# A change to a kernel

A Trainium2 kernel in raw Bass. Each change is traced through the code before it is run; then its result is given, and at the end why.

## The inputs

From the reference program:

~~~python
kernel_name = 'mk_xattn_ffn_d1_seqx_r4_17b2b6'
~~~

The reference program's inputs, by name, type and shape:

~~~text
x: float32 [1, 2048, 256]
ctx_1024: float32 [1, 1601, 256]
L0_xattn_w1: float32 [256, 1024]
L0_xattn_b1: float32 [1024]
L0_xattn_w2: float32 [1024, 256]
L0_xattn_b2: float32 [256]
L0_xattn_g1: float32 [256]
L0_xattn_beta1: float32 [256]
L0_xattn_g2: float32 [256]
L0_xattn_beta2: float32 [256]
L0_xattn_g3: float32 [256]
L0_xattn_beta3: float32 [256]
L0_ffn_wg: float32 [8, 256]
L0_ffn_w1: float32 [8, 512, 256]
L0_ffn_w3: float32 [8, 512, 256]
L0_ffn_w2: float32 [8, 256, 512]
~~~

## The kernel

This version passes the check below. Parts that the changes do not touch are left out, as marked.

~~~python
import numpy as np
import concourse.bass as bass
from concourse import mybir
from contextlib import ExitStack
F32, F16, U32, I32 = mybir.dt.float32, mybir.dt.float16, mybir.dt.uint32, mybir.dt.int32
ALU = mybir.AluOpType
ACT = mybir.ActivationFunctionType
X = mybir.AxisListType.X
P = 128
S, D = 2048, 256
L = 1601
DFF = 1024
NE, NI = 8, 512
TOP = 2
NT = S // P
# ... lines 16 to 20 left out
CH = 4 * P
TB = 4
NB = NT // TB
def full_tiles(blocks):
    return -(-(blocks * TB * TOP * P - NE * (P - 1)) // P)
PHASES = ((NB - 2, 0, full_tiles(NB - 2)),
          (NB - 1, full_tiles(NB - 2), full_tiles(NB - 1)),
          (NB, full_tiles(NB - 1), (TOP * S + NE * (P - 1)) // P))
EPS = 1e-5
# ... lines 30 to 40 stand in the diff
SPARE = 4
def xattn_ffn_moe(nc, x, z, zT, w1, w2, wgT, we, b1, rows, out):
    with ExitStack() as ctx:
        def sb(name, shape, dt=F32):
            return ctx.enter_context(nc.sbuf_tensor(name, shape, dt))
# ... lines 46 to 52 stand in the diff
        tri = sb("tri", [P, P], F16)
        ones = sb("ones", [P, P], F16)
# ... lines 55 to 62 left out
        jot = sb("jot", [P, NJ])
# ... lines 64 to 82 left out
        xin = sb("xin", [P, 2, TB, D])
# ... lines 84 to 90 left out
        ph = probT[:].rearrange("p s a t c -> p (s a t c)")
        prow = prob[:].bitcast(F16)
        ROW = 3328
        TURNS = ((0, 1024), (1024, 2048), (2048, ROW))
        def row_cols(q, a, c):
            at, w = c * 2 * CH + a * (CH if c < 3 else P), CW[c]
            return prow[:, q, at:at + w]
        def prob_t(q, a, m, r):
            c, k = m // 4, m % 4
            at = q * 2 * NT * P + c * 2 * CH + a * (CH if c < 3 else P) + k * P
            return ph[:r, at:at + P]
        def ybT(u, a, k):
            if u >= 3:
                at = a * 2 * NT * P + ROW + k * 2 * P
# ... lines 105 to 113 left out
        ys = y[:, RING:2 * RING, :]
        qst = sb("qst", [P, 2, D])
# ... lines 116 to 139 left out
        topf = sb("topf", [P, TB, TOP])
        dl = sb("dl", [P, TB])
# ... lines 142 to 150 stand in the diff
        taken = sb("taken", [P, NE])
        more = sb("more", [P, NE])
        skip = sb("skip", [P, NE])
        def inside(buf, at, shape, dt=F32):
            n = int(np.prod(shape[1:]))
# ... lines 156 to 162 stand in the diff
        oh = inside(u, 96, [P, TOP, TB, NE])
        slot = inside(u, 160, [P, TB, NE])
        prod = inside(u, 192, [P, TB, NE])
        jump = inside(u, 224, [P, NJ, NE - 1])
        used = inside(nrm, 0, [P, NE, NT])
        upto = inside(nrm, 128, [P, NE, NE])
# ... lines 169 to 177 stand in the diff
        psT = ps[4:6]
        psO = ps[6:8]
        psQ = ps[2:4]
        acc = ps[4:8]
        p16 = probT[:, 1].rearrange("p a t c -> p (a t c)").rearrange("p (s a c) -> p s a c", s=4, a=2)
        names = """vec_in b1_in x_pair x_in0 x_in1 x_in2 x_in3 consts fill_made z_in0 z_in1 z_in2 z_in3 stage_in0 stage_in1 st_hi st_lo
            l0_stat l0_agg l0_var l0_rstd l0_nrm l0_vhi l0_vlo l0_tr l0_hi l0_lo
            s_scores s_exp s_lo s_pv s_rinv s_u s_stat s_agg s_var s_rstd s_nrm s_gam s_y
            c_scores c_cmax c_nmax c_bias c_exp c_lo c_t00 c_t01 c_t02 c_t10 c_t11 c_t12 c_pv c_rsum c_rinv c_u c_stat c_agg c_var
# ... lines 187 to 195 stand in the diff
        def slot_of(q, n, r=P):
            return stage[:r, q, :n] if q < 2 else prob[:r, 1, (q - 2) * PW:(q - 2) * PW + n]
# ... lines 198 to 229 left out
        def wait(eng, name, n):
            eng.wait_ge(sm[name], n)
# ... lines 232 to 280 left out
        def rest_load(sp, m):
# ... lines 282 to 290 left out
            place, name, _ = rest_place(m)
# ... lines 292 to 297 left out
        def rest_lo(dve, m):
            piece = expert_piece(rest[m])
            wait(dve, "st_hi", G_FF + m + 1)
            nc.vector.scalar_tensor_tensor(piece[3], rest_place(m)[0], piece[4], piece[2], ALU.mult,
                                           ALU.subtract).then_inc(sm["st_lo"], 1)
# ... lines 303 to 337 left out
        SELF_PIECES.update({s: 1 for s in range(33, NG)})
        assert sum(SELF_PIECES.values()) == N_SELF
# ... lines 340 to 346 stand in the diff
        def q_cols(t):
            if t < 2:
                return psQ[t][:, P:P + D]
            return psT[0][:, :D] if t == 2 else psO[t % 2][:, D:]
        def psU(f):
            return ps[(f + 1) % 3]
        def spare(n):
            return 2 - 2 * (n % 2)
        def h_bank(j, half):
            return ps[3] if j < NB - 1 else ps[spare(H_AT) + half]
        def lg_cols(j):
            return ps[3][:, P:P + TB * NE] if j < NB - 1 else ps[spare(LOGITS_AT)][:, :TB * NE]
        def rk_cols(j):
# ... lines 360 to 365 stand in the diff
            return psT[s % 2][:, D:].bitcast(F16)
        block = ctx.enter_context(nc.Block())
        def store_x1(sp, j):
            wait(sp, "n_x1", j + 1)
            sp.dma_start(out[j * TB * P:(j + 1) * TB * P, :].rearrange("(m p) d -> p m d", p=P),
                         y[:, j * TB:(j + 1) * TB, :]).then_inc(sm["x1_out"], 16)
        def store_h(sp, j):
            wait(sp, "m_hlo", j + 1)
            sp.dma_start(hrow[j * TB * P:(j + 1) * TB * P, :].rearrange("(m p) c -> p m c", p=P),
                         hs.rearrange("p m a d -> p m (a d)")).then_inc(sm["h_out"], 16)
        @block.sync
        def _(sp):
# ... lines 378 to 386 left out
                load_y(b * TB, (b + 1) * TB, f"x_in{b}")
            for g in range(SLOTS):
# ... lines 389 to 397 stand in the diff
                sp.dma_start(out[rows_, :], zero.bitcast(F32)).then_inc(sm["fill_out"], 16)
            for g in range(SLOTS, N_SELF):
                self_load(sp, g)
            def turn(t, p):
                a, b = TURNS[p]
                q = t % 2
                sp.wait_ge(sm["c_lo"], C_CH * t + (p + 1 if p < 2 else C_CH))
                if t > 1:
                    sp.wait_ge(sm["c_pv"], t - 1)
# ... lines 407 to 417 left out
            for i in range(NT - 1):
# ... lines 419 to 434 left out
                        for m in range(6):
                            rest_load(sp, m)
# ... lines 437 to 453 stand in the diff
                    wait(sp, "e_down", n - RING + 1)
                wait(sp, "e_alo", n + 1)
                sp.dma_start_transpose(actT[:, s].rearrange("p a k c -> p (a k) c"),
# ... lines 457 to 464 stand in the diff
            store_h(sp, 2)
# ... lines 466 to 485 stand in the diff
        def _(pool):
            g = nc.gpsimd
            inc = lambda r: r.then_inc(sm["consts"], 1)
# ... lines 489 to 496 left out
            wait(pool, "consts", 8)
# ... lines 498 to 509 left out
            def l0_vlo(b):
                wait(pool, "l0_vhi", b + 1)
                g.tensor_tensor(yvl[:, b * TB:(b + 1) * TB, :], y[:, b * TB:(b + 1) * TB, :],
                                yvh[:, b * TB:(b + 1) * TB, :D], ALU.subtract).then_inc(sm["l0_vlo"], 1)
# ... lines 514 to 518 left out
            iota = lambda o, pat, base=0, mult=0: inc(g.iota(o, pattern=pat, base=base, channel_multiplier=mult,
                                                             allow_small_or_imprecise_dtypes=True))
            inc(g.affine_select(out=tri[:], in_=tri[:], compare_op=ALU.is_gt, fill=0.0, base=0,
                                pattern=[[1, P]], channel_multiplier=-1))
            iota(iota8[:], [[1, NE]])
            iota(ebase[:], [[BL * P, NE]])
            iota(cuts[:], [[P, NT]])
# ... lines 526 to 535 stand in the diff
                return vec[:, row, :].unsqueeze(1).broadcast_to([P, n, D])
            def ln_rstd(pre, i, q):
                pool.wait_ge(sm[pre + "var"], i + 1)
                g.tensor_tensor(rstd[:, q, :], veps[:, q, :], expo[:, 0:1], ALU.pow).then_inc(sm[pre + "rstd"], 1)
            def ln_affine(pre, i, q, row):
                pool.wait_ge(sm[pre + "rstd"], i + 1)
                g.tensor_scalar(nrm[:, q, :], u[:, q, :], mv[:, q, 0:1], rstd[:, q, :], ALU.subtract,
                                ALU.mult).then_inc(sm[pre + "nrm"], 1)
                pool.wait_ge(sm[pre + "nrm"], i + 1)
                g.tensor_tensor(nrm[:, q, :], nrm[:, q, :], vec[:, row, :], ALU.mult).then_inc(sm[pre + "gam"], 1)
                pool.wait_ge(sm[pre + "gam"], i + 1)
                g.tensor_tensor(y[:, i, :], nrm[:, q, :], vec[:, row + 1, :], ALU.add).then_inc(sm[pre + "y"], 1)
# ... lines 548 to 550 left out
            def s_affine(j):
                b = y[:, j * TB:(j + 1) * TB, :]
                wait(pool, "s_nrm", TB * (j + 1))
                g.tensor_tensor(b, b, bc(0), ALU.mult).then_inc(sm["s_gam"], 1)
                wait(pool, "s_gam", j + 1)
                g.tensor_tensor(b, b, bc(1), ALU.add).then_inc(sm["s_y"], 1)
            wait(pool, "vec_in", 16)
            for s in range(NG):
# ... lines 559 to 562 left out
                    l0_vlo(L0_VLO[s])
                if s in S_ROWS:
# ... lines 565 to 571 stand in the diff
                return y[:, j * TB:(j + 1) * TB, :]
            def x_beta(j):
                wait(pool, f"x2_in{j % 2}", 16 * (j // 2 + 1))
                g.tensor_tensor(xin[:, j % 2], xin[:, j % 2], bc(1), ALU.add).then_inc(sm["f_xb"], 1)
            def y_b2(j):
                wait(pool, "f_ytr", j + 1 if j < 3 else len(UNITS))
                g.tensor_tensor(blk(j), blk(j), bc(4), ALU.add).then_inc(sm["n_yb"], 1)
# ... lines 579 to 581 left out
            def out_norm(j):
                rstd_of("n_", j)
                wait(pool, "n_rstd", j + 1)
                for m in range(TB):
                    g.tensor_scalar(blk(j)[:, m, :], blk(j)[:, m, :], mv4[:, m, 0:1], rstd4[:, m:m + 1],
                                    ALU.subtract, ALU.mult).then_inc(sm["n_nrm"], 1)
                wait(pool, "n_nrm", TB * (j + 1))
                g.tensor_tensor(blk(j), blk(j), bc(0), ALU.mult).then_inc(sm["n_gam"], 1)
                wait(pool, "n_gam", j + 1)
                wait(pool, "f_xb", j + 1)
                g.tensor_tensor(blk(j), blk(j), xin[:, j % 2], ALU.add).then_inc(sm["n_x1"], 1)
            def h_norm(j):
                rstd_of("m_", j)
                wait(pool, "m_rstd", j + 1)
                if j:
                    wait(pool, "r_logit", j)
# ... lines 598 to 611 stand in the diff
                if i - 3 in FIRST and i != NT - 1:
                    h_norm(FIRST[i - 3])
# ... lines 614 to 616 left out
                    out_norm(FIRST[i - 1])
                if i in FIRST:
# ... lines 619 to 631 stand in the diff
                return PHASES[p][0] * TB * P if p < 2 else S + SPARE * P
            def gather(n):
                if n >= RING:
                    wait(pool, "e_xtr", n - RING + 1)
# ... lines 636 to 644 stand in the diff
                if n in (1, 2) or n == PHASES[p][1] > 0:
                    wait(pool, f"e_add{1 - n % 2}", 16 * ((n - 1) // 2 + 1))
                elif n:
                    done = pool.value_load(before[0:1, n:n + 1], min_val=16, max_val=16 * NJ)
                    pool.wait_ge(sm[f"e_add{1 - n % 2}"], done)
                    if n == NJ - 1:
                        pool.wait_ge(sm[f"e_add{n % 2}"], done)
                    g.tensor_tensor(gap[:, n:n + 1], expo[:, 0:1], expo[:, 0:1], ALU.mult)
# ... lines 653 to 681 stand in the diff
            a = nc.scalar
            def copy(o, i):
                return a.activation(o, i, ACT.Copy)
            def l0_his(b):
                for k in range(KD):
                    wait(act_, "l0_tr", KD * b + k + 1)
                    copy(yT[:, 0, k, b * TB:(b + 1) * TB, :],
                         ps[2 + k][:].rearrange("p (m t) -> p m t", m=TB)).then_inc(sm["l0_hi"], 1)
                copy(yvh[:, b * TB:(b + 1) * TB, :D], y[:, b * TB:(b + 1) * TB, :]).then_inc(sm["l0_vhi"], 1)
            def c_exps(t, c):
                q, w = t % 2, CW[c]
                act_.wait_ge(sm["c_bias"], t + 1)
# ... lines 694 to 696 left out
            def q_hi(t):
                act_.wait_ge(sm["c_qtr"], t + 1)
                copy(qT[:, t % 2, 0, :, :], q_cols(t).rearrange("p (k t) -> p k t", k=KD)).then_inc(sm["c_qhi"], 1)
            def s_exps(s):
                w = width_of(GROUPS[s][1])
                wait(act_, "s_scores", s + 1)
                a.activation(p16[:, s % 4, 0, :w], ps[s % 2][:, :w], ACT.Exp, bias=shift[:], scale=SM).then_inc(sm["s_exp"], 1)
                a.activation(ps[s % 2][:, :w], ps[s % 2][:, :w], ACT.Exp, bias=shift[:], scale=SM).then_inc(sm["s_exp"], 1)
            l0_his(0)
            wait(act_, "consts", 11)
            for s in range(NG):
                s_exps(s)
                if s in L0_TRANS:
                    l0_his(L0_TRANS[s])
# ... lines 711 to 717 stand in the diff
                c_exps(0, c)
            q_hi(2)
            split_step(split_hi, act_, 0)
            wait(act_, "st_lo", N_SELF)
            def c_step(i):
                for c in range(C_CH):
# ... lines 724 to 729 left out
            def y_hi(u):
                wait(act_, "f_ytr", u + 1)
                for k in range(KD):
                    copy(ybT(u, 0, k)[:, cols(u)], psY(u, k)).then_inc(sm["f_yhi"], 1)
            def relu(u, f):
                n, w = u * KF + f, UNITS[u][2] * P
                wait(act_, "f_up", n + 1)
                if f >= 4:
                    wait(act_, "f_dn", (KF - 1) * u + f - 3)
                elif u == 4:
                    wait(act_, "f_down", NT - 2)
                a.activation(hidT[:, 0, n % 4, :w], psU(f)[:, :w], ACT.Relu, bias=b1c[:, f:f + 1], scale=1.0 / WS)
                a.activation(psU(f)[:, :w], psU(f)[:, :w], ACT.Relu, bias=b1c[:, f:f + 1],
                             scale=1.0 / WS).then_inc(sm["f_hi"], 1)
            def h_hi(j):
                wait(act_, "m_h", TB * (j + 1))
                if j:
                    wait(act_, "h_out", 16 * j)
                copy(hs[:, :, 0, :], h4).then_inc(sm["m_hhi"], 1)
            def h_copy(j, n):
                wait(act_, "h_tr", 2 * j + n + 1)
                copy(hT[:, 2 * n:2 * n + 2].rearrange("p m a k c -> p (m a k c)"),
                     h_bank(j, n)[:].bitcast(F16)).then_inc(sm["h_cp"], 1)
            def gates(j):
                wait(act_, "r_dl", j + 1)
                a.activation(ex[:], dl[:], ACT.Exp).then_inc(sm["r_exp"], 1)
            def rest_his(m):
                if m == 0:
                    act_.wait_ge(sm["c_scores"], C_CH * NT)
# ... lines 759 to 837 left out
        def _(pe):
# ... lines 839 to 938 left out
            def c_pv(i):
# ... lines 940 to 1005 left out
            def h_trans(j, half):
                wait(pe, "m_hlo", j + 1)
                if j < NB - 1:
                    pe.wait_ge(sm["c_lo"], C_CH * min(AFTER_OF[j + 1] + 2, NT))
                if half and j < NB - 1:
                    wait(pe, "h_cp", 2 * j + 1)
# ... lines 1012 to 1017 left out
                r.then_inc(sm["h_tr"], 1)
            def logits(j):
                wait(pe, "h_cp", 2 * (j + 1))
                for m in range(TB):
                    for k in range(KD):
                        r = mm3(lg_cols(j)[:, m * NE:(m + 1) * NE], lambda a: hT[:, m, a, k, :],
# ... lines 1024 to 1043 stand in the diff
                        y_trans(3, NT - 1)
                    c_step(i)
# ... lines 1046 to 1048 left out
                c_pv(i)
# ... lines 1050 to 1091 left out
            def expert_of(n):
                for p in range(1, 3):
                    if n == PHASES[p][1]:
                        wait(pe, "r_tab", p + 1)
                expert[n] = pe.value_load(tab[0:1, 0, n:n + 1], min_val=0, max_val=(NE - 1) * NP)
            def e_ups(n, q):
                at = expert[n]
                pe.wait_ge(sm["e_xcp"], n + 1)
                if not (isinstance(n, int) and n < 2):
                    pe.wait_ge(sm["e_alo"], n - 1)
# ... lines 1102 to 1107 left out
                r.then_inc(sm["e_up"], 1)
            def e_downs(n, s):
                q = s % 2
                at = expert.pop(n)
# ... lines 1112 to 1115 left out
                if not (isinstance(n, int) and n < 2):
                    pe.wait_ge(sm["e_y"], n - 1)
# ... lines 1118 to 1121 left out
                r.then_inc(sm["e_down"], 1)
# ... lines 1123 to 1128 left out
            c_pv(NT - 1)
            up(3, 5)
            down(3, 2, i)
# ... lines 1132 to 1137 stand in the diff
            y_trans(4, i)
            down(3, 7, i)
            up(4, 0)
            up(4, 1)
            up(4, 2)
            down(4, 0, i)
# ... lines 1144 to 1149 stand in the diff
            h_trans(2, 1)
            down(4, 3, i)
# ... lines 1152 to 1163 left out
            wait(pe, "r_tab", 1)
# ... lines 1165 to 1168 left out
            wait(pe, "r_rk", NB - 1)
            wait(pe, "r_used", 2)
# ... lines 1171 to 1173 left out
            def e_step(n, s, nxt=True, between=None, banks=None):
# ... lines 1175 to 1178 left out
                if between:
                    wait(pe, "e_alo", n)
# ... lines 1181 to 1191 left out
            def routing_read(j):
                wait(pe, "r_rk", j + 1)
                wait(pe, "r_used", j - (NB - 3) + 1)
# ... lines 1195 to 1200 stand in the diff
                e_step(n, n % RING, n + 1 < NJ)
            def last_turn():
                for a, done in enumerate(("e_ahi", "e_alo")):
# ... lines 1204 to 1213 left out
        def _(dve):
            v = nc.vector
            links = [0]
            def link(ins):
                links[0] += 1
                ins.then_inc(sm["chain"], 1)
                dve.wait_ge(sm["chain"], links[0])
            def normalise(pre, src, q, i):
                dve.wait_ge(sm[pre + "rstd"], i + 1)
                v.tensor_scalar(nrm[:, q, :], src, mv[:, q, 0:1], rstd[:, q, :], ALU.subtract,
                                ALU.mult).then_inc(sm[pre + "nrm"], 1)
            def aggregate4(pre, b):
# ... lines 1226 to 1228 left out
                v.tensor_scalar(veps4[:], mv4[:, :, 1], EPS, None, ALU.add).then_inc(sm[pre + "var"], 1)
            def normalise4(pre, src, dst, b, done):
                wait(dve, pre + "rstd", b + 2 if pre == "l0_" else b + 1)
                for m in range(TB):
                    v.tensor_scalar(dst(m), src(m), mv4[:, m, 0:1], rstd4[:, m:m + 1], ALU.subtract,
                                    ALU.mult).then_inc(sm[done], 1)
# ... lines 1235 to 1318 left out
            def s_los(s):
                w = width_of(GROUPS[s][1])
                wait(dve, "s_exp", 2 * (s + 1))
                v.tensor_tensor(p16[:, s % 4, 1, :w], ps[s % 2][:, :w], p16[:, s % 4, 0, :w],
                                ALU.subtract).then_inc(sm["s_lo"], 1)
            def s_rows(j):
                def inverse(m):
                    wait(dve, "s_pv", TB * j + m + 1)
                    v.reciprocal(srinv[:, m:m + 1], acc[m][:, D:D + 1]).then_inc(sm["s_rinv"], 1)
                def add_to_y(m):
                    n = TB * j + m
                    wait(dve, "s_rinv", n + 1)
                    v.scalar_tensor_tensor(y[:, n, :], acc[m][:, :D], srinv[:, m:m + 1], y[:, n, :], ALU.mult,
                                           ALU.add).then_inc(sm["s_u"], 1)
# ... lines 1333 to 1340 left out
            def s_stats(j):
# ... lines 1342 to 1348 left out
                v.tensor_scalar(sveps[:], smv[:, :, 1], EPS, None, ALU.add).then_inc(sm["s_var"], 1)
            def s_norm(j):
                wait(dve, "s_rstd", j + 1)
                for m in range(TB):
                    v.tensor_scalar(y[:, TB * j + m, :], y[:, TB * j + m, :], smv[:, m, 0:1], srstd[:, m:m + 1],
# ... lines 1354 to 1363 stand in the diff
                s_los(s)
                if s in S_ROWS:
# ... lines 1366 to 1384 left out
            def c_los(t, c):
                q, w = t % 2, CW[c]
                dve.wait_ge(sm["c_exp"], C_CH * t + c + 1)
                v.tensor_tensor(row_cols(q, 1, c), ps[c][:, :w], row_cols(q, 0, c),
                                ALU.subtract).then_inc(sm["c_lo"], 1)
# ... lines 1390 to 1441 left out
            def out_tile(j, m):
# ... lines 1443 to 1445 left out
                v.scalar_tensor_tensor(y[:, n, :], ps[4 + m][:, :D], 1.0 / WS, y[:, n, :],
                                       ALU.mult, ALU.add).then_inc(sm["n_u"], 1)
# ... lines 1448 to 1451 left out
            def out_moments(j):
                wait(dve, "n_stat", TB * (j + 1))
                if j:
                    wait(dve, "m_h", TB * j)
# ... lines 1456 to 1471 left out
            def x1_stats(j, m):
                wait(dve, "n_x1", j + 1)
                v.bn_stats(stat4[:, m, :], y[:, j * TB + m, :]).then_inc(sm["m_stat"], 1)
            def x1_aggr(j):
                wait(dve, "m_stat", TB * (j + 1))
                aggregate4("m_", j)
            def h_norm(j):
                if j:
                    wait(dve, "r_logit", j)
                normalise4("m_", lambda m: y[:, j * TB + m, :], lambda m: h4[:, m, :], j, "m_h")
# ... lines 1482 to 1488 stand in the diff
                v.tensor_scalar(lg.rearrange("p m e -> p (m e)"), lg_cols(j), 1.0 / WS, None,
                                ALU.mult).then_inc(sm["r_lg"], 1)
            def choose(j):
                wait(dve, "r_lg", j + 1)
# ... lines 1493 to 1497 left out
                link(r)
                v.tensor_tensor(dl[:], top[:, :, 1], top[:, :, 0], ALU.subtract).then_inc(sm["r_dl"], 1)
                link(v.tensor_copy(topf[:], topi[:, :, 0:TOP]))
                for c in range(TOP):
                    r = v.tensor_tensor(oh[:, c], iota8[:].unsqueeze(1).broadcast_to([P, TB, NE]),
# ... lines 1503 to 1515 stand in the diff
                    wait(dve, "r_count", j)
                v.tensor_tensor(slot, rk_cols(j).rearrange("p (m e) -> p m e", m=TB),
                                ebase[:].unsqueeze(1).broadcast_to([P, TB, NE]), ALU.add).then_inc(sm["r_rk"], 1)
            def place(j):
# ... lines 1520 to 1527 stand in the diff
                    dve.wait_ge(sm["c_y"], 14 + 2 * p)
                cut = cuts if p == 2 else cutf
                v.tensor_tensor(used, count_cols(p).unsqueeze(2).broadcast_to([P, NE, NT]),
                                cut[:].unsqueeze(1).broadcast_to([P, NE, NT]), ALU.is_gt).then_inc(sm["r_used"], 1)
            def table_starts(p):
                _, n0, n1 = PHASES[p]
                nj, n = n1 - n0, NE - 1
                pa = past[:, :nj, :]
                wait(dve, "r_used", p + 1)
# ... lines 1537 to 1545 left out
            def table(p):
                _, n0, n1 = PHASES[p]
                nj, n = n1 - n0, NE - 1
                pa, ju, at = past[:, :nj, :], jump[:, :nj, :], slice(n0, n1)
# ... lines 1550 to 1553 left out
                link(v.tensor_tensor(ju, pa, skip[:, :n].unsqueeze(1).broadcast_to([P, nj, n]), ALU.mult))
                v.tensor_reduce(tabf[:, 1, at], ju, X, ALU.add)
                link(v.tensor_reduce(tabf[:, 0, at], pa, X, ALU.add))
                v.tensor_scalar(tab[:, 0, at], tabf[:, 0, at], float(NP), None, ALU.mult)
                link(v.tensor_tensor(differ[:, n0 + 1:n1], tabf[:, 0, n0 + 1:n1], tabf[:, 0, n0:n1 - 1], ALU.not_equal))
# ... lines 1559 to 1568 stand in the diff
                    link(v.tensor_scalar(more[:], more[:], float(nj), 0.0, ALU.add, ALU.max))
                    if p:
                        link(v.tensor_tensor(more[:], more[:], rem[:], ALU.min))
                        link(v.tensor_tensor(taken[:], taken[:], more[:], ALU.add))
# ... lines 1573 to 1627 left out
            rest_lo(dve, 0)
            for f in range(5):
# ... lines 1630 to 1637 stand in the diff
                    rest_lo(dve, REST_AT[3][f])
            for m in range(TB):
                x1_stats(2, m)
# ... lines 1641 to 1646 stand in the diff
                hid_lo(4, f)
                if f == 2:
# ... lines 1649 to 1657 left out
            def gated(n, q):
                dve.wait_ge(sm["e_sil"], n + 1)
                v.scalar_tensor_tensor(ps[2 * q + 1][:], ps[2 * q + 1][:], 1.0 / WS, sil[:, q, :], ALU.mult,
                                       ALU.mult).then_inc(sm["e_act"], 1)
            def act_lo(n, s):
                dve.wait_ge(sm["e_ahi"], n + 1)
                v.tensor_tensor(arow[:, s, 1, :], ps[2 * (s % 2) + 1][:], arow[:, s, 0, :],
                                ALU.subtract).then_inc(sm["e_alo"], 1)
            def weighted(n, s):
                dve.wait_ge(sm["e_down"], n + 1)
                if isinstance(n, int) and n < RING:
# ... lines 1669 to 1676 stand in the diff
                act_lo(n, s)
            j = NB - 1
# ... lines 1679 to 1685 left out
            for n in range(2, E_LOOP):
                gated(n, n % 2)
                if n == LOGITS_AT:
                    choose_read(j)
# ... lines 1690 to 1695 stand in the diff
                if n == LOGITS_AT:
                    choose(j)
# ... lines 1698 to 1712 stand in the diff
                if n == RANKS_AT + 1:
# ... lines 1714 to 1719 stand in the diff
            wait(dve, "e_ltr", 2)
            v.tensor_copy(actT[:, (NJ - 1) % RING, 1].rearrange("p k c -> p (k c)"),
                          last_bank(1)).then_inc(sm["e_lcp"], 1)
            weighted(NJ - 2, (NJ - 2) % RING)
            weighted(NJ - 1, (NJ - 1) % RING)
# ... lines 1725 to 1752 left out
~~~

## The check

Each version is built for the chip and then run in the instruction-level simulator with its race detector on. The run must end, and the outputs must be finite and agree with the reference within bounds. A version can fail by a data race, a semaphore race, a deadlock, NaN or inf, wrong values, a read of memory that it has not written, or a refusal by the build. The simulator fills memory that was never written with NaN and refuses most reads of bytes that still belong to an earlier tile. The race detector takes semaphore waits and drains, with what follows from them, as order. Queue order serves between TensorE's matmuls and transposes, except in the row-tile case below; on another engine it does not order a compute instruction's write after an earlier compute instruction's read, whatever the distance. It also counts as data races, when nothing orders them, two engines on one PSUM bank and 32-partition quadrant, reads included; two matmuls from different row tiles of one tiling mode into one bank and quadrant; and two Pool instructions in which different Q7 cores both read or both write the same 16 partitions, the cores being counted from each operand's start partition. A wait on an engine's compute instruction covers its earlier compute instructions. Most reads of SBUF or PSUM bytes last written under another tensor's name are refused, padding included.

## Change 1, to the kernel above

~~~diff
--- before.py
+++ after.py
@@ -30,11 +30,11 @@
 WS = 64.0
 SM = float(D) ** -0.5
 MASKED = -60000.0
+GS = 1024.0
 SELF_SHIFT = -6.0
 NP = KD * 2 + KI * D // CH
 NJ = (TOP * S + NE * (P - 1)) // P
 BL = NT
-LISTS = (NE - 1) * BL + NJ
 PW = 832
 PARTS = ((0, 0), (0, 1), (1, 0))
 RING, AHEAD, BEHIND = 4, 6, 3
@@ -46,7 +46,6 @@
         def sem(name):
             return ctx.enter_context(nc.semaphore(name))
         hrow = nc.dram_tensor("hrow", (S + SPARE * P, 2 * D), F16, kind="Internal").ap()
-        lists = nc.dram_tensor("lists", (LISTS * P, 2), U32, kind="Internal").ap()
         ident = sb("ident", [P, P])
         ident16 = sb("ident16", [P, P], F16)
         mask = sb("mask", [P, P], F16)
@@ -142,9 +141,8 @@
         ex = sb("ex", [P, TB])
         den = sb("den", [P, TB])
         cho = sb("cho", [P, NT, NE], F16)
-        slotf = sb("slotf", [P, TOP, TB])
-        slots = sb("slots", [P, TOP, NT], U32)
-        recs = sb("recs", [P, NT, TOP, 2], U32)
+        vals = sb("vals", [P, 3, NT, TOP], F16)
+        iotaP = sb("iotaP", [P, P], F16)
         ntile = sb("ntile", [P, NE])
         icum = sb("icum", [P, NE])
         rem = sb("rem", [P, NE])
@@ -156,7 +154,6 @@
             v = buf[:].rearrange("p a b -> p (a b)")[:, at:at + n].bitcast(dt)
             names = " ".join("abc"[:len(shape) - 1])
             return v.rearrange(f"p ({names}) -> p {names}", **{k: d for k, d in zip("abc", shape[1:])})
-        fill = inside(qst, 0, [P, LISTS, 2], U32)
         lg = inside(u, 0, [P, TB, NE])
         top = inside(u, 32, [P, TB, 8])
         topi = inside(u, 64, [P, TB, 8], U32)
@@ -169,9 +166,35 @@
         past = inside(nrm, 192, [P, NJ, NE - 1])
         tabf = inside(qst, 0, [P, 2, NJ])
         tab = inside(qst, 2 * NJ, [P, 2, NJ], U32)
-        rec = inside(qst, 4 * NJ, [P, NJ, 2], U32)
+        ridx = inside(qst, 4 * NJ, [P, NJ], U32)
+        rgate = inside(qst, 5 * NJ, [P, NJ])
         differ = inside(qst, 6 * NJ, [P, NJ])
         before = inside(qst, 7 * NJ, [P, NJ], U32)
+        tkey = inside(qst, 8 * NJ, [P, NJ])
+        N2 = PHASES[2][2] - PHASES[2][1]
+        padi = inside(qst, 9 * NJ, [P, 24])
+        padded = inside(qst, 9 * NJ + 24, [P, N2])
+        gf = inside(qst, 9 * NJ + 48, [P, TB, TOP])
+        slotf = inside(qst, 9 * NJ + 56, [P, TB, TOP])
+        sloti = inside(qst, 9 * NJ + 64, [P, TB, TOP], U32)
+        rowi = inside(qst, 9 * NJ + 72, [P, TB, TOP], U32)
+        bsum = inside(qst, 9 * NJ + 80, [P, NE])
+        keys = inside(qst, 9 * NJ + 89, [P, NT, TOP])
+        flat16 = qst[:].rearrange("p a b -> p (a b)").bitcast(F16)
+        run = flat16[:, 18 * NJ + 242:18 * NJ + 242 + NB * NE].rearrange("p (j e) -> p j e", e=NE)
+        places = flat16[:, 18 * NJ + 274:18 * NJ + 274 + NT * TOP].rearrange("p (t c) -> p t c", c=TOP)
+        def hot_rows(j):
+            at = j * TB * TOP * P if j < NB - 1 else 5120
+            return ph[:, at:at + TB * TOP * P].rearrange("p (k r) -> p k r", r=P)
+        def pairs_of(p):
+            return PHASES[p][0] * TB * TOP
+        def hot_tiles(p):
+            n = PHASES[p][2] - PHASES[p][1]
+            return ph[:, 6144:6144 + pairs_of(p) * n].rearrange("p (k n) -> p k n", n=n)
+        def spread(p):
+            n = PHASES[p][2] - PHASES[p][1]
+            home = ph[:, 6848:7424] if p < 2 else xin[:].rearrange("p q m d -> p (q m d)").bitcast(F16)
+            return home[:, :pairs_of(p) * 3 * n].rearrange("p (k a n) -> p k a n", a=3, n=n)
         ps = [ctx.enter_context(nc.psum_tensor(f"ps{n}", [P, CH], F32)) for n in range(8)]
         C_CH = -(-L // CH)
         CW = [CH] * (C_CH - 1) + [L - CH * (C_CH - 1)]
@@ -187,9 +210,9 @@
             c_rstd c_nrm c_gam c_y c_qtr c_qhi c_qlo
             f_ytr f_yhi f_ylo f_up f_hi f_lo f_dn f_down f_xb
             n_yb n_u n_stat n_agg n_var n_rstd n_nrm n_gam n_cen n_x1 x2_in0 x2_in1
-            m_stat m_agg m_var m_rstd m_h m_hhi m_hlo h_tr h_cp r_logit r_lg r_rk r_used r_dl r_exp r_cho r_rank r_slot r_rec
-            h_out x1_out fill_out rec_out r_count r_tab chain
-            rec_in0 rec_in1 rec_in2 rec_in3 e_x0 e_x1 e_x2 e_x3 e_a0 e_a1 e_a2 e_a3 e_xtr e_xcp e_up e_sil e_act e_ahi e_alo e_down e_y
+            m_stat m_agg m_var m_rstd m_h m_hhi m_hlo h_tr h_cp r_logit r_lg r_rk r_used r_dl r_exp r_cho r_rank r_run
+            h_out x1_out fill_out r_count r_tab r_made r_listed r_list chain
+            e_x0 e_x1 e_x2 e_x3 e_a0 e_a1 e_a2 e_a3 e_xtr e_xcp e_up e_sil e_act e_ahi e_alo e_down e_y
             e_add0 e_add1 e_ltr e_lcp""".split()
         sm = {n: sem(n) for n in names}
         SLOTS = 4
@@ -340,7 +363,8 @@
         def pieces_at(s):
             n = sum(SELF_PIECES[b] for b in SELF_PIECES if b < s)
             return range(n, n + SELF_PIECES.get(s, 0))
-        H_AT, LOGITS_AT, RANKS_AT = 6, 7, 8
+        H_AT, LOGITS_AT, RANKS_AT = 7, 8, 9
+        LISTS_AT = {3: 1, RANKS_AT + 3: 2}
         E_LOOP = 14
         def psY(u, k):
             return (psO[k] if u == 4 else psT[k])[:, :UNITS[u][2] * P]
@@ -360,6 +384,9 @@
             return ps[3][:, P + TB * NE:P + 2 * TB * NE] if j < NB - 1 else ps[spare(RANKS_AT) + 1][:, :TB * NE]
         def count_cols(p):
             return ps[3 if p < 2 else spare(RANKS_AT)][:, CH - NE:]
+        def list_cols(p):
+            bank = ps[3] if p == 0 else ps[spare([n for n in LISTS_AT if LISTS_AT[n] == p][0])]
+            return bank[:, :3 * (PHASES[p][2] - PHASES[p][1])]
         def last_bank(a):
             return ps[2 - 2 * ((NJ - 1) % 2) + a][:].bitcast(F16)[:, :CH]
         def x_bank(s):
@@ -389,9 +416,7 @@
                 self_load(sp, g)
             sp.dma_start(vec[:].rearrange("p a d -> p (a d)"), rows[:5 * D].partition_broadcast(P)).then_inc(sm["vec_in"], 16)
             sp.dma_start(b1c[:], b1).then_inc(sm["b1_in"], 16)
-            wait(sp, "fill_made", 3)
-            sp.dma_start(lists.rearrange("(p r) c -> p (r c)", p=P), fill.rearrange("p r c -> p (r c)")
-                         ).then_inc(sm["fill_out"], 16)
+            wait(sp, "fill_made", 1)
             for n in range(SPARE):
                 rows_ = slice(S + n * P, S + (n + 1) * P)
                 sp.dma_start(hrow[rows_, :], zero).then_inc(sm["fill_out"], 16)
@@ -437,17 +462,6 @@
                 if i in FIRST_OUT:
                     store_x1(sp, FIRST_OUT.index(i))
                     load_x(2 + FIRST_OUT.index(i), "x2_in")
-            def load_rec(n, q):
-                at = sp.value_load(tab[0:1, 1, bass.ds(n, 1)], min_val=0, max_val=LISTS - 1)
-                sp.dma_start(rec[:, n, :], lists[bass.ds(at * P, P), :]).then_inc(sm[f"rec_in{q}"], 16)
-            def lists_ready(phase):
-                wait(sp, "r_tab", phase + 1)
-                wait(sp, "rec_out", 16 * TOP * TB * PHASES[phase][0])
-            def load_recs(n0, n1):
-                for n in range(n0, n1):
-                    if n >= 4:
-                        wait(sp, f"rec_in{n % 4}", 16 * (n // 4))
-                    load_rec(n, n % 4)
             def act_turn(n):
                 s = n % RING
                 if n >= RING:
@@ -457,8 +471,6 @@
                                        arow[:, s].rearrange("p a c -> p (a c)")).then_inc(sm[f"e_a{s}"], 16)
             for m in range(6, PLACES):
                 rest_load(sp, m)
-            lists_ready(0)
-            load_recs(*PHASES[0][1:])
             for m in range(PLACES, len(rest)):
                 rest_load(sp, m)
             store_x1(sp, 2)
@@ -466,20 +478,10 @@
             for n in range(NJ):
                 if n < NJ - 1:
                     act_turn(n)
-                if n == 1:
+                if n == 2:
                     store_x1(sp, NB - 1)
-                if n == 2:
-                    lists_ready(1)
-                if 0 <= 2 * (n - 2) < PHASES[1][2] - PHASES[1][1]:
-                    at = PHASES[1][1] + 2 * (n - 2)
-                    load_recs(at, min(at + 2, PHASES[1][2]))
                 if n == H_AT:
                     store_h(sp, NB - 1)
-                if n == RANKS_AT + 4:
-                    lists_ready(2)
-                at = PHASES[2][1] + n - RANKS_AT - 4
-                if PHASES[2][1] <= at < NJ:
-                    load_recs(at, at + 1)
             wait(sp, "e_add0", 16 * ((NJ + 1) // 2))
             wait(sp, "e_add1", 16 * (NJ // 2))
         @block.gpsimd
@@ -526,10 +528,11 @@
             iota(cutf[:], [[P, NT]], P - 1)
             iota(jot[:], [[1, NJ]])
             iota(adds[:], [[16, (NJ + 1) // 2], [0, 2]])
-            iota(recs[:].rearrange("p t c w -> p t (c w)"), [[P, NT], [0, 2 * TOP]], 0, 1)
-            iota(fill, [[1, LISTS], [0, 2]], 0, LISTS)
+            iota(iotaP[:], [[1, P]])
+            iota(vals[:, 0], [[P, NT], [0, TOP]], 1, 1)
+            iota(padi.rearrange("p (b a) -> p b a", a=SPARE), [[0, 24 // SPARE], [P, SPARE]], S + 1, 1)
             inc(g.memset(tri8[:], 1.0))
-            wait(pool, "consts", 21)
+            wait(pool, "consts", 22)
             inc(g.affine_select(out=tri8[:], in_=tri8[:], compare_op=ALU.is_ge, fill=0.0, base=0,
                                 pattern=[[1, NE], [-1, NE]], channel_multiplier=0))
             def bc(row, n=TB):
@@ -565,7 +568,7 @@
                     s_rstd(S_ROWS[s])
                 if s in S_NORM:
                     s_affine(S_NORM[s])
-            wait(pool, "fill_out", 16 * (1 + 2 * SPARE))
+            wait(pool, "fill_out", 16 * 2 * SPARE)
             s_rstd(NB - 1)
             s_affine(NB - 1)
             def blk(j):
@@ -598,14 +601,6 @@
                 for m in range(TB):
                     g.tensor_scalar(h4[:, m, :], blk(j)[:, m, :], mv4[:, m, 0:1], rstd4[:, m:m + 1],
                                     ALU.subtract, ALU.mult).then_inc(sm["m_h"], 1)
-            def scatter(j, ms):
-                wait(pool, "r_slot", j + 1)
-                wait(pool, "r_rec", TOP * (j + 1))
-                for m in ms:
-                    for c in range(TOP):
-                        t = j * TB + m
-                        g.indirect_dma_start(lists, bass.IndirectOffsetOnAxis(slots[:, c, t:t + 1], 0),
-                                             recs[:, t, c, :], None).then_inc(sm["rec_out"], 16)
             for i in range(NT):
                 if i == 1:
                     wait(pool, "vec_in", 32)
@@ -619,13 +614,9 @@
                     j = FIRST[i]
                     y_b2(j)
                     x_beta(j)
-                    if j == 2:
-                        pool.wait_ge(sm["c_t02"], 16 * (NT // 2))
-                        scatter(0, range(TB))
-                        scatter(1, range(TB))
+            y_b2(NB - 1)
             h_norm(2)
             x_beta(NB - 1)
-            y_b2(NB - 1)
             def phase_of(n):
                 return [p for p, (_, n0, n1) in enumerate(PHASES) if n0 <= n < n1][0]
             def rows_of(p):
@@ -636,9 +627,9 @@
                 p = phase_of(n)
                 wait(pool, "h_out", 16 * PHASES[p][0])
                 wait(pool, "x1_out", 16 * min(NB - 1, PHASES[p][0]))
-                wait(pool, f"rec_in{n % 4}", 16 * (n // 4 + 1))
+                wait(pool, "r_list", p + 1)
                 g.indirect_dma_start(xg[:, n % RING, :], None, hrow[:rows_of(p), :],
-                                     bass.IndirectOffsetOnAxis(rec[:, n, 0:1], 0)).then_inc(sm[f"e_x{n % RING}"], 16)
+                                     bass.IndirectOffsetOnAxis(ridx[:, n:n + 1], 0)).then_inc(sm[f"e_x{n % RING}"], 16)
             def add(n):
                 p = phase_of(n)
                 wait(pool, "x1_out", 16 * PHASES[p][0])
@@ -653,29 +644,19 @@
                 if 2 <= n < NJ - 1:
                     wait(pool, f"e_add{n % 2}", 16 * (n // 2))
                 wait(pool, "e_y", n + 1)
-                g.indirect_dma_start(out[:rows_of(p), :], bass.IndirectOffsetOnAxis(rec[:, n, 0:1], 0),
+                g.indirect_dma_start(out[:rows_of(p), :], bass.IndirectOffsetOnAxis(ridx[:, n:n + 1], 0),
                                      ys[:, n % RING, :], None, compute_op=ALU.add).then_inc(sm[f"e_add{n % 2}"], 16)
-            def recs_loaded(p):
-                for q in range(4):
-                    wait(pool, f"rec_in{q}", 16 * ((PHASES[p][2] - q + 3) // 4))
-            for n in range(4):
+            for n in range(AHEAD - 1):
                 gather(n)
-            recs_loaded(0)
-            scatter(NB - 2, range(TB))
-            gather(4)
             for n in range(NJ):
+                if n + AHEAD - 1 < NJ:
+                    gather(n + AHEAD - 1)
+                if n:
+                    add(n - 1)
                 if n == 1:
                     rstd_of("n_", NB - 1)
                 if n == 2:
                     rstd_of("m_", NB - 1)
-                if n == RANKS_AT:
-                    recs_loaded(1)
-                if 0 <= n - RANKS_AT < TB:
-                    scatter(NB - 1, (n - RANKS_AT,))
-                if n + AHEAD - 1 < NJ:
-                    gather(n + AHEAD - 1)
-                if n:
-                    add(n - 1)
             add(NJ - 1)
         @block.scalar
         def _(act_):
@@ -711,7 +692,7 @@
                 for n in pieces_at(s):
                     self_hi(act_, n)
                 if s == Q_AT:
-                    wait(act_, "fill_out", 16 * (1 + 2 * SPARE))
+                    wait(act_, "fill_out", 16 * 2 * SPARE)
                     q_hi(0)
                     q_hi(1)
             for c in range(C_CH):
@@ -1024,20 +1005,31 @@
                                 lambda b: wgs[:, b, k, :], k == 0, k == KD - 1)
                 r.then_inc(sm["r_logit"], 1)
             def ranks(j):
-                wait(pe, "consts", 22)
+                wait(pe, "consts", 23)
                 wait(pe, "r_cho", j + 1)
+                if j:
+                    wait(pe, "r_run", j)
                 for m in range(TB):
                     n = j * TB + m
                     o = rk_cols(j)[:, m * NE:(m + 1) * NE]
                     r = t.matmul(o, tri[:], cho[:, n, :], start=True, stop=n == 0)
-                    for b in range(n):
-                        r = t.matmul(o, ones[:], cho[:, b, :], start=False, stop=b == n - 1)
+                    for b in range(m):
+                        r = t.matmul(o, ones[:], cho[:, j * TB + b, :], start=False, stop=j == 0 and b == m - 1)
+                    if j:
+                        r = t.matmul(o, ones[:], run[:, j - 1, :], start=False, stop=True)
                 r.then_inc(sm["r_rank"], 1)
             def counts(p):
-                tiles = PHASES[p][0] * TB
-                for n in range(tiles):
-                    r = t.matmul(count_cols(p), ones[:], cho[:, n, :], start=n == 0, stop=n == tiles - 1)
-                r.then_inc(sm["r_count"], 1)
+                wait(pe, "r_run", PHASES[p][0])
+                t.matmul(count_cols(p), ones[:], run[:, PHASES[p][0] - 1, :], start=True,
+                         stop=True).then_inc(sm["r_count"], 1)
+            def make_lists(p):
+                wait(pe, "r_made", p + 1)
+                n = TB * TOP
+                for k in range(pairs_of(p)):
+                    r = t.matmul(list_cols(p), hot_rows(k // n)[:, k % n, :],
+                                 spread(p)[:, k].rearrange("p a n -> p (a n)"),
+                                 start=k == 0, stop=k == pairs_of(p) - 1)
+                r.then_inc(sm["r_listed"], 1)
             for i in range(NT - 1):
                 if i not in AFTER:
                     if i == NT - 2:
@@ -1132,6 +1124,8 @@
             up(3, 6)
             down(3, 3, i)
             up(3, 7)
+            pe.wait_ge(sm["c_lo"], C_CH * NT)
+            make_lists(0)
             down(3, 4, i)
             down(3, 5, i)
             down(3, 6, i)
@@ -1144,6 +1138,7 @@
             up(4, 3)
             down(4, 1, i)
             up(4, 4)
+            wait(pe, "r_list", 1)
             h_trans(2, 0)
             down(4, 2, i)
             up(4, 5)
@@ -1195,6 +1190,9 @@
             work = {H_AT: lambda: h_pair(NB - 1), LOGITS_AT: lambda: logits(NB - 1), RANKS_AT: lambda: routed(NB - 1)}
             read = {H_AT: lambda: wait(pe, "h_cp", 2 * NB), LOGITS_AT: lambda: wait(pe, "r_lg", NB),
                     RANKS_AT: lambda: routing_read(NB - 1)}
+            for at, p in LISTS_AT.items():
+                work[at] = lambda p=p: make_lists(p)
+                read[at] = lambda p=p: wait(pe, "r_list", p + 1)
             for n in range(2, E_LOOP):
                 e_step(n, n % RING, True, work.get(n), read.get(n - 1))
             for n in range(E_LOOP, NJ):
@@ -1354,10 +1352,7 @@
                                     ALU.subtract, ALU.mult).then_inc(sm["s_nrm"], 1)
             def empty_records():
                 v.memset(zero.bitcast(U32), 0).then_inc(sm["fill_made"], 1)
-                wait(dve, "consts", 22)
-                v.memset(fill[:, :, 1], 0).then_inc(sm["fill_made"], 1)
-                v.tensor_scalar(fill[:, :, 0], fill[:, :, 0], SPARE * P - 1, S, ALU.bitwise_and,
-                                ALU.bitwise_or).then_inc(sm["fill_made"], 1)
+                wait(dve, "consts", 23)
             def later(f, *args):
                 return lambda: f(*args)
             for s in range(NG):
@@ -1482,7 +1477,6 @@
             def h_lo(j):
                 wait(dve, "m_hhi", j + 1)
                 v.tensor_tensor(hs[:, :, 1, :], h4, hs[:, :, 0, :], ALU.subtract).then_inc(sm["m_hlo"], 1)
-            recf = recs[:].bitcast(F32)
             def choose_read(j):
                 wait(dve, "r_logit", j + 1)
                 dve.wait_ge(sm["c_nrm"], AFTER_OF[min(j, 2) + 1] + 1)
@@ -1503,13 +1497,20 @@
                                         topf[:, :, c].unsqueeze(2).broadcast_to([P, TB, NE]), ALU.is_equal)
                 link(r)
                 v.tensor_tensor(cho[:, j * TB:(j + 1) * TB, :], oh[:, 0], oh[:, 1], ALU.add).then_inc(sm["r_cho"], 1)
+                wait(dve, "r_cho", j + 1)
+                link(v.tensor_reduce(bsum, cho[:, j * TB:(j + 1) * TB, :].rearrange("p m e -> p e m"), X, ALU.add))
+                if j:
+                    v.tensor_tensor(run[:, j, :], run[:, j - 1, :], bsum, ALU.add).then_inc(sm["r_run"], 1)
+                else:
+                    v.tensor_copy(run[:, j, :], bsum).then_inc(sm["r_run"], 1)
             def weigh(j):
                 b = slice(j * TB, (j + 1) * TB)
                 wait(dve, "r_exp", j + 1)
-                link(v.tensor_scalar(den[:], ex[:], 1.0, WS, ALU.add, ALU.mult))
-                v.reciprocal(recf[:, b, 0, 1], den[:]).then_inc(sm["r_rec"], 1)
-                wait(dve, "r_rec", TOP * j + 1)
-                v.tensor_tensor(recf[:, b, 1, 1], ex[:], recf[:, b, 0, 1], ALU.mult).then_inc(sm["r_rec"], 1)
+                link(v.tensor_scalar(den[:], ex[:], 1.0, 1.0 / GS, ALU.add, ALU.mult))
+                link(v.reciprocal(gf[:, :, 0], den[:]))
+                link(v.tensor_tensor(gf[:, :, 1], ex[:], gf[:, :, 0], ALU.mult))
+                link(v.tensor_copy(vals[:, 1, b, :], gf))
+                link(v.tensor_tensor(vals[:, 2, b, :], gf, vals[:, 1, b, :], ALU.subtract))
             def place_read(j):
                 wait(dve, "r_rank", j + 1)
                 if 0 < j < NB - 1:
@@ -1520,8 +1521,44 @@
                 wait(dve, "r_rk", j + 1)
                 for c in range(TOP):
                     link(v.tensor_tensor(prod, slot, oh[:, c], ALU.mult))
-                    link(v.tensor_reduce(slotf[:, c, :], prod, X, ALU.add))
-                v.tensor_copy(slots[:, :, j * TB:(j + 1) * TB], slotf[:]).then_inc(sm["r_slot"], 1)
+                    link(v.tensor_reduce(slotf[:, :, c], prod, X, ALU.add))
+                b = slice(j * TB, (j + 1) * TB)
+                link(v.tensor_copy(sloti, slotf))
+                link(v.tensor_scalar(rowi, sloti, P - 1, None, ALU.bitwise_and))
+                link(v.tensor_copy(places[:, b, :], rowi))
+                link(v.tensor_tensor(keys[:, b, :], slotf, places[:, b, :], ALU.subtract))
+            def rows_hot(j):
+                b = slice(j * TB, (j + 1) * TB)
+                k = TB * TOP
+                dve.wait_ge(sm["c_pv"], NT - 1 if j < 2 else NT)
+                link(v.tensor_tensor(hot_rows(j), iotaP[:].unsqueeze(1).broadcast_to([P, k, P]),
+                                     places[:, b, :].rearrange("p t c -> p (t c)").unsqueeze(2).broadcast_to([P, k, P]),
+                                     ALU.is_equal))
+            def tiles_hot(p):
+                _, n0, n1 = PHASES[p]
+                k, n = pairs_of(p), n1 - n0
+                dve.wait_ge(sm["c_pv"], NT)
+                link(v.tensor_tensor(hot_tiles(p), keys.rearrange("p t c -> p (t c)")[:, :k].unsqueeze(2).broadcast_to([P, k, n]),
+                                     tkey[:, n0:n1].unsqueeze(1).broadcast_to([P, k, n]), ALU.is_equal))
+            def spread_vals(p):
+                _, n0, n1 = PHASES[p]
+                k, n = pairs_of(p), n1 - n0
+                for a in range(3):
+                    r = v.tensor_tensor(spread(p)[:, :, a, :], hot_tiles(p),
+                                        vals[:, a].rearrange("p t c -> p (t c)")[:, :k].unsqueeze(2).broadcast_to([P, k, n]),
+                                        ALU.mult)
+                r.then_inc(sm["r_made"], 1)
+            def list_read(p):
+                _, n0, n1 = PHASES[p]
+                wait(dve, "r_listed", p + 1)
+                o = list_cols(p).rearrange("p (a n) -> p a n", a=3)
+                v.tensor_copy(rgate[:, n0:n1], o[:, 1, :])
+                if p < 2:
+                    link(v.tensor_scalar(ridx[:, n0:n1], o[:, 0, :], -1.0, None, ALU.add))
+                else:
+                    link(v.scalar_tensor_tensor(padded, o[:, 0, :], 0.0, padi[:, :n1 - n0], ALU.is_equal, ALU.mult))
+                    link(v.scalar_tensor_tensor(ridx[:, n0:n1], o[:, 0, :], -1.0, padded, ALU.add, ALU.add))
+                v.tensor_tensor(rgate[:, n0:n1], o[:, 2, :], rgate[:, n0:n1], ALU.add).then_inc(sm["r_list"], 1)
             def table_counts(p):
                 wait(dve, "r_count", p + 1)
                 if p < 2:
@@ -1559,10 +1596,10 @@
                 link(v.scalar_tensor_tensor(before[:, n0 + 1:n1], differ[:, n0 + 1:n1], 16.0, adds[:, n0:n1 - 1],
                                             ALU.mult, ALU.add))
                 if p:
-                    v.scalar_tensor_tensor(tab[:, 1, at], tabf[:, 1, at], taken[:, 0:1], jot[:, :nj], ALU.add,
-                                           ALU.add).then_inc(sm["r_tab"], 1)
+                    link(v.scalar_tensor_tensor(tkey[:, at], tabf[:, 1, at], taken[:, 0:1], jot[:, :nj], ALU.add, ALU.add))
                 else:
-                    v.tensor_tensor(tab[:, 1, at], tabf[:, 1, at], jot[:, :nj], ALU.add).then_inc(sm["r_tab"], 1)
+                    link(v.tensor_tensor(tkey[:, at], tabf[:, 1, at], jot[:, :nj], ALU.add))
+                v.tensor_scalar(tkey[:, at], tkey[:, at], float(P), None, ALU.mult).then_inc(sm["r_tab"], 1)
                 if p < 2:
                     wait(dve, "r_tab", p + 1)
                     link(v.tensor_tensor(more[:], rem[:], icum[:], ALU.subtract))
@@ -1630,8 +1667,12 @@
                 hid_lo(3, f)
                 if f in REST_AT[3]:
                     rest_lo(dve, REST_AT[3][f])
+            rows_hot(0)
+            rows_hot(1)
             for f in ROWS:
                 f("c_", i, q)
+            tiles_hot(0)
+            spread_vals(0)
             for f in range(5, KF):
                 hid_lo(3, f)
                 if f in REST_AT[3] and f < KF - 1:
@@ -1641,6 +1682,7 @@
             x1_aggr(2)
             y_lo(4)
             rest_lo(dve, REST_AT[3][KF - 1])
+            list_read(0)
             for m in range(2):
                 out_tile(NB - 1, m)
             for f in range(KF):
@@ -1669,8 +1711,8 @@
                     wait(dve, "x1_out", 16 * (NB - 2))
                 else:
                     dve.wait_ge(sm[f"e_add{s % 2}"], 8 * (n - s % 2) - 16)
-                v.tensor_scalar(ys[:, s, :], psO[s % 2][:, :D], rec.bitcast(F32)[:, n, 1:2], None,
-                                ALU.mult).then_inc(sm["e_y"], 1)
+                v.tensor_scalar(ys[:, s, :], psO[s % 2][:, :D], rgate[:, n:n + 1], 1.0 / (GS * WS),
+                                ALU.mult, ALU.mult).then_inc(sm["e_y"], 1)
             def e_step(n, s):
                 gated(n, s % 2)
                 weighted(n - BEHIND, (n - BEHIND) % RING)
@@ -1690,6 +1732,8 @@
                 if n == RANKS_AT:
                     place_read(j)
                     table_counts(2)
+                if n in LISTS_AT:
+                    list_read(LISTS_AT[n])
                 if n >= BEHIND:
                     weighted(n - BEHIND, (n - BEHIND) % RING)
                 act_lo(n, n % RING)
@@ -1698,15 +1742,20 @@
                 if n == RANKS_AT:
                     weigh(j)
                     place(j)
+                    rows_hot(j)
                 if n == 2:
+                    rows_hot(2)
+                    tiles_hot(1)
+                    spread_vals(1)
+                if n == 3:
                     moments(j)
                     centre(j)
-                if n == 3:
+                if n == 4:
                     first_out(j)
                     for m in range(TB):
                         x1_stats(j, m)
                     x1_aggr(j)
-                if n == 4:
+                if n == 5:
                     h_norm(j)
                 if n == H_AT - 1:
                     h_lo(j)
@@ -1714,6 +1763,8 @@
                     table_starts(2)
                 if n == RANKS_AT + 2:
                     table(2)
+                    tiles_hot(2)
+                    spread_vals(2)
             for n in range(E_LOOP, NJ):
                 e_step(n, n % RING)
             weighted(NJ - 3, (NJ - 3) % RING)
~~~

### Trace

1. The hunks in order.
 - GS=1024 is added. LISTS, the DRAM tensor `lists` and the tensors `slots` and `recs` go. `vals` and `iotaP` come.
 - `fill` and `rec` leave `qst`. `ridx`, `rgate`, `tkey`, `padi`, `padded`, `gf`, `slotf`, `sloti`, `rowi`, `bsum`, `keys`, `run` and `places` enter it.
 - `hot_rows`, `hot_tiles` and `spread` lie in `ph` (probT), but `spread` for p=2 in `xin`.
 - Semaphores r_slot, r_rec, rec_out and rec_in* go. r_run, r_made, r_listed and r_list come.
 - H_AT, LOGITS_AT and RANKS_AT become 7, 8, 9. LISTS_AT={3:1,12:2}. `list_cols` uses ps[3] and spare banks.
 - SP loses the list fill and the record loads, and store_x1(3) moves to n==2.
 - Pool: new iotas, consts up to 23, no scatter, gathers wait on r_list, y_b2(3) moves up.
 - ACT: the fill_out count is lower.
 - PE: ranks and counts through `run`, plus make_lists.
 - DVE: choose, weigh, place, rows_hot, tiles_hot, spread_vals, list_read, tkey in table, a new weighted scale, block 3 steps shifted.

2. Sizes. full_tiles(2)=ceil(1032/128)=9, full_tiles(3)=17, NJ=5112//128=39. PHASES=((2,0,9),(3,9,17),(4,17,39)), N2=22. In `qst` (512 words): tkey 312-351, padi 351-375, padded 375-397, gf 399-407, slotf to 415, sloti to 423, rowi to 431, bsum 431-439, keys 440-472, run halves 944-976 (words 472-488), places halves 976-1008 (words 488-504). Nothing overlaps and all fits. Whether an unseen line uses these words of `qst` earlier is left out.

3. `ph` has 8192 halves. hot_rows are 0-3072 and 5120-6144. hot_tiles is at most 32*22=704, ending at 6848. spread(0)=16*3*9=432 and spread(1)=24*3*8=576, ending at 7424, exactly where ybT a=1 starts (4096+3328). The ybT a=0 area starts at 3328. spread(2)=2112 halves against 4096 in `xin`. These are disjoint.

4. Can the f16 values be inexact? `iota(vals[:, 0], [[P, NT], [0, TOP]], 1, 1)` runs 1..2048, all exact in f16. Gates are at most 1024 with a low part. Run counts are at most 2048. Each list sum has one nonzero term. Phases 0 and 1 hold only full tiles, so `-1.0` never meets an empty row. In phase 2 an empty row gives -1+2049+p+128a, at most 2559, inside S+512. The final scale 1/(GS*WS) undoes GS and WS. Values close.

5. Ranks: at j=0, m=0 the tri matmul stops itself. At j=0, m=2 the b=1 matmul stops. At j=3 the `run[:, 2, :]` matmul stops. `wait(pe, "r_run", j)` covers run[j-1]. counts(0) reads run[1] after r_run 2. These agree with the old sums.

6. Constants: two Pool iotas are removed and three added, so the memset of tri8 is the 22nd and the affine_select the 23rd. PE and DVE wait 23. fill_made now has one increment and one wait of 1. fill_out is 8 DMAs = 128, matching `16 * 2 * SPARE`. Closed.

7. PE make_lists(0) writes ps[3][:, :27]. `pe.wait_ge(sm["c_lo"], C_CH * NT)` puts it after the last score reads. Does it deadlock? DVE reaches spread_vals(0) after hid_lo(3,4) and the c_pv 16 rows. PE has issued c_pv(15) by then, and up(3,7) on ps[2] needs only hid_lo(3,4). Then list_read(0) waits r_listed 1, and h_trans(2,0) on ps[3] waits `r_list` 1. No cycle and no bank clash.

8. probT reuse: rows_hot(0) and rows_hot(1) wait c_pv 15, so q=0 (tile 14) is free. The upper half waits c_pv 16. spread(1) overwrites spread(0) after list_read(0) has waited r_listed 1. Closed.

9. Expert steps. spare(3)=0, spare(7)=0, spare(8)=2, spare(9)=0, spare(12)=2. Work at n uses the banks of (n+1)%2 after `wait(pe, "e_alo", n)`. make_lists(1) at n=3 needs r_made 2 from the end of DVE n=2. make_lists(2) at n=12 needs r_made 3 from the end of DVE n=11. Pool gather(17) comes in iteration 12, after add(10), which needs weighted(10) at DVE n=13. list_read(2) at DVE n=12 precedes that, so it does not depend on Pool getting there. store_x1(3) at SP n=2 waits for first_out at DVE n=4, whose weighted(1) needs only act_turn(1). No cycle.

10. DVE read-after-write, instruction by instruction. `link` waits after its instruction. In choose, `r_cho` is waited before the reduce, and bsum is linked. run[j] is read by choose(j+1) after many chain waits. In weigh, place and rows_hot every producer is linked. rgate reaches `weighted` through r_list, the gather, PE and e_down. These close.

11. tkey: the unscaled value is linked, then `v.tensor_scalar(tkey[:, at], tkey[:, at], float(P), None, ALU.mult).then_inc(sm["r_tab"], 1)` rewrites it. Who waits for this write on DVE? The next line is `if p < 2:` with `wait(dve, "r_tab", p + 1)` inside it. For p=0 and p=1 the read in tiles_hot is ordered. For p=2 the branch is skipped.

12. Follow p=2 at n=RANKS_AT+2=11: `table(2)`, then `tiles_hot(2)`. tiles_hot begins `dve.wait_ge(sm["c_pv"], NT)`, which PE satisfied long before and which says nothing about the tensor_scalar. Its first instruction reads `tkey[:, n0:n1]`, columns 17..38, the bytes just rewritten. The link inside tiles_hot comes after that read. Does queue order or the pipeline drain close it? The Trainium skill's VectorE page says the DRAIN does not make a same-engine read-after-write safe and that a semaphore removes the stale read. Between two VectorE instructions the race detector takes only semaphore waits and explicit drains, with what follows from them, as order. The tail of table() after the p<2 block is left out; the printed lines hold no wait for p=2. Formerly the last write for p=2 went to `tab`, whose row 1 SP read behind r_tab, so no DVE wait was needed there.

13. Other places: spread_vals(2) writes `xin` after first_out at n=4, and x_beta(3) comes earlier through f_xb. Padding rows of adjacent adds differ by residue n%4. Neither gives an earlier fault.

14. Weighing: placement, arithmetic, banks and semaphore counts close on the printed lines. One fault remains: tiles_hot(2) reads tkey directly behind its in-place scaling on VectorE, with no wait on r_tab 3 or the chain. It occurs on every schedule unless an unprinted line of table() waits. The forecast is a data race on `qst` in expert step 11.

Verdict before the run: it fails with a data race (chance of passing: 22 in 100).

### Result

The version failed with a data race.

~~~text
RaceCondition: Single-core race (core 0)
READ(qst) without proper synchronization with prior op WRITE(qst) which is DVE instruction #904, but this READ is only synchronized with DVE instructions through #903.
Prior Instruction I-13401 : DVE TensorScalarPtr wait:S[chain]>=124 out=[dt.float32@qst_set+329:[[512, 128], [1, 22]]] in=[dt.float32@qst_set+329:[[512, 128], [1, 22]], 128] op0=AluOpType.mult reverse0=False op1=AluOpType.bypass reverse1=False apply_transpose=False is_tensor_scalar_addr=False is_scalar_tensor_tensor=False is_tensor_tensor_scan=False negate_second_output=False  update:S[r_tab]++1
Current Instruction I-13403 : DVE TensorTensor wait:S[c_pv]>=16 out=[dt.float16@probT_set+6144:[[8192, 128], [1, 704]]] in=[dt.float32@qst_set+440:[[512, 128], [1, 32], [0, 22]], dt.float32@qst_set+329:[[512, 128], [0, 32], [1, 22]]] op=AluOpType.is_equal  update:S[chain]++1
~~~

## Trying a fix

Steps 11, 12 and 14 found it: DVE #904, the TensorScalarPtr rewriting `qst_set+329` and raising `r_tab`, is tkey's scaling for p=2; the racing TensorTensor waiting `c_pv` >= 16 opens tiles_hot(2). Waiting on `r_tab` at that reader serves every phase.

~~~diff
--- before.py
+++ after.py
@@ -1538,4 +1538,5 @@
                 _, n0, n1 = PHASES[p]
                 k, n = pairs_of(p), n1 - n0
+                wait(dve, "r_tab", p + 1)
                 dve.wait_ge(sm["c_pv"], NT)
                 link(v.tensor_tensor(hot_tiles(p), keys.rearrange("p t c -> p (t c)")[:, :k].unsqueeze(2).broadcast_to([P, k, n]),
~~~

For p=2 the wait asks for the third increment of `r_tab`, which the scaling itself raises, so the read of `tkey` follows the write. The scaling stands earlier in the DVE stream and depends on nothing later, so no deadlock arises; p=0 and p=1 already held this count. The remaining risk is a fault hidden behind it, in list_read(2), the phase 2 gathers and adds, or the final values. The printed lines there agree. Chance of passing: 77 in 100.

The patched version passed the check.

The pass confirms that the missing order was the wait on `r_tab`, and that no hidden fault in the last phase fails this check; the patched version was not run on a chip. The patch cures the fault and gives up nothing of the change. The calls of `table` for p=0 and p=1 stand in left-out lines. The pass shows that they precede the matching `tiles_hot`, since otherwise VectorE would wait for its own later instruction. Moving the printed wait in `table` ahead of `if p < 2:` would be another place to mend.

## Why change 1 failed

The deciding rule is in the task's check: outside TensorE only semaphore waits and drains order a read after a write, on one engine too. Before the change the last write went to `tab`, and SP read its row 1 behind `r_tab`. The Trainium skill's VectorE page reports stale same-engine reads measured on trn2 with no semaphore between consecutive ops, so a chip could compare with unscaled keys and build wrong lists (not run).

The trace in hindsight. Steps 11 and 12 decided it, and they hold. Step 12 rested on the left-out tail of `table`; "only synchronized with DVE instructions through #903" settles that no wait for this write stands there. Step 2 left open any earlier use of the new `qst` words, and step 9 leaned on the partly printed `e_step`. The patched version's pass shows that the check objects to neither. The trace named no second fault.

To carry over. When a result once read by another engine gains a reader on the engine that writes it, TensorE aside, check on every branch that a drain, or a wait that covers its last write, in-place rewrites included, stands before the read. A wait on a later compute instruction of the writing engine covers that write too. A wait under a condition such as `if p < 2:` leaves the last phase open unless another wait or a drain covers it.
